# A change to a kernel

A Trainium2 kernel in raw Bass. Each change is traced through the code before it is run; then its result is given, and at the end why.

## The inputs

The reference program's inputs, by name, type and shape:

~~~text
L0_attn_x: float32 [16, 256, 128]
L0_attn_W_qkv: float32 [128, 384]
L0_attn_ln_gamma: float32 [8]
L0_attn_ln_beta: float32 [8]
L0_attn_W_proj: float32 [128, 128]
L0_attn_b_proj: float32 [128]
L0_ffn_Wqkv: float32 [6, 128, 3072]
L0_ffn_q_scale: float32 [6, 64]
L0_ffn_k_scale: float32 [6, 64]
L0_ffn_Wo: float32 [6, 1024, 128]
L0_ffn_ln_g: float32 [6, 128]
L0_ffn_ln_b: float32 [6, 128]
L0_ffn_W1: float32 [6, 128, 682]
L0_ffn_b1: float32 [6, 682]
L0_ffn_W2: float32 [6, 341, 128]
L0_ffn_b2: float32 [6, 128]
~~~

## The kernel

This version passes the check below. Parts that the changes do not touch are left out, as marked.

~~~python
import numpy as np
import concourse.bass as bass
from concourse import mybir
from contextlib import ExitStack
F32 = mybir.dt.float32
F32R = mybir.dt.float32r
I32 = mybir.dt.int32
ALU = mybir.AluOpType
ACT = mybir.ActivationFunctionType
AX = mybir.AxisListType
P = 128
SEQS, LEN, DM = 16, 256, 128
TOKENS = SEQS * LEN
BLOCKS = LEN // P
TILES = TOKENS // P
W1N, H1, DH1 = 64, 16, 8
DEPTH, HEADS, DH, WIN = 6, 16, 64, 32
INNER = HEADS * DH
PAIRS = HEADS // 2
UNIT = 512
KEYS = 2 * WIN
RING = 4
NBLOCKS = SEQS * BLOCKS
NORMS = 2 * HEADS + BLOCKS
QK_SCALE = 8.0
LN_EPS = 1e-5
HID = int(DM * 4 * 2 / 3)
# ... lines 28 to 32 left out
LN_IN_SCALE = 65536.0
HALF_LOG = 5.545177444479562
def consts():
    half = np.arange(0, DH, 2, dtype=np.float32)
# ... lines 37 to 42 left out
    scale = (base[None, :].astype(np.float32) ** power[:, None]).astype(np.float32)
    scale = np.concatenate([scale, scale], -1)
    sign = np.concatenate([-np.ones(DH // 2), np.ones(DH // 2)]).astype(np.float32)
    cos, sin = np.cos(freqs), np.sin(freqs)
    rot = np.stack([QK_SCALE * cos * scale, QK_SCALE * sin * scale * sign,
                    cos / scale, sin / scale * sign]).astype(np.float32)
    rot = rot.reshape(4, BLOCKS, P, DH).transpose(2, 0, 1, 3).copy()
    i, j = np.arange(P)[:, None], np.arange(KEYS)[None, :]
    seen = (i % WIN <= j) & (j <= i % WIN + WIN)
# ... lines 52 to 60 stand in the diff
    with ctx:
        def sb(name, shape, dt=F32):
            return ctx.enter_context(nc.sbuf_tensor(name, shape, dt))
        def sem(name):
            return ctx.enter_context(nc.semaphore(name))
        X1 = sb("X1", [P, TILES, DM])
# ... lines 67 to 77 stand in the diff
        wo_sb = sb("wo_sb", [P, PAIRS, DM])
        w1_raw = sb("w1_raw", [P, 2 * HID])
# ... lines 80 to 89 left out
        sq = sb("sq", [P, 2, INNER])
        ts = sb("ts", [P, 2, INNER])
        qk = sb("qk", [P, 2, 2, INNER])
# ... lines 93 to 96 left out
        qT = sb("qT", [P, PAIRS, 4, 2 * WIN])
        kT = sb("kT", [P, PAIRS, WIN + LEN])
        VA = sb("VA", [P, RING, INNER])
        VB = sb("VB", [P, RING, INNER])
        Sx = sb("Sx", [P, 2, PAIRS, 2, KEYS])
        mx = sb("mx", [P, 2, HEADS])
        den = sb("den", [P, 2, HEADS])
        rden = sb("rden", [P, 2, HEADS])
        PT = sb("PT", [P, PAIRS, P])
        oT = sb("oT", [P, PAIRS, P])
# ... lines 107 to 116 left out
        PA0, PA1, PB, PC = (ctx.enter_context(nc.psum_tensor(f"pair{i}", [P, 1024], F32)) for i in range(4))
        banks = [x[:, k * 512:(k + 1) * 512] for x in (PA0, PA1, PB, PC) for k in range(2)]
        STEP = {
            "q_done": 1, "k_done": 1, "v_done": 1, "squared": 2, "rotated": 2, "summed": 2, "guarded": 1, "ln_done": 1,
            "seeded": 1, "newton": 3, "normed": 1, "added": 2, "scaled": 2, "qkT_done": 2, "qkT_kept": 2, "s_done": 1,
# ... lines 122 to 124 left out
        PER_SEQ = {
            "xs_hi": 2, "xs_ready": 2, "turned": 1, "measured": 1, "averaged": 1, "centred": 1, "varied": 1, "xn_done": 1,
            "turned_back": 1, "x_kept": 1, "low_done": 1, "w1_done": 3, "gelu_done": 3, "gated": 3, "w2_done": 1, "x_done": 1,
# ... lines 128 to 140 stand in the diff
        ENGINES = 4
        PHASE_AHEAD = ENGINES + 1
        def meet(e, number):
            e.drain().then_inc(S["phase"], 1)
# ... lines 145 to 163 stand in the diff
        def rep(ap, n, inner):
            return ap.rearrange("p (o d) -> p o d", o=1).broadcast_to([P, n, inner])
        def h3(ap, d):
            return ap.rearrange("p (n d) -> p n d", d=d)
        V_ = nc.vector
        T_ = nc.tensor
        A_ = nc.scalar
        G_ = nc.gpsimd
        def mm(out, lhsT, rhs, start=True, stop=True, **k):
# ... lines 173 to 391 stand in the diff
            def at(self, t):
                self.t = t
                return self
            def times(self, n):
                if isinstance(self.turn, int):
                    return self.turn * n
                if n not in self.known:
                    self.known[n] = self.e.snap(self.turn * n)
# ... lines 400 to 424 left out
        def steps(e, step):
# ... lines 426 to 435 left out
        def project(pair, high, low, first):
# ... lines 437 to 449 left out
        def step_pe(e, pl):
# ... lines 451 to 454 left out
            if pl.has(0):
# ... lines 456 to 469 left out
                project(one, high, low, 0).then_inc(S["q_done"], 1)
# ... lines 471 to 494 left out
            if pl.has(3):
# ... lines 496 to 501 left out
                for a in range(PAIRS):
                    for w, values in enumerate((VB, VA)):
                        for pair in range(2):
                            for odd in range(2):
                                rows = slice(pair * KEYS, (pair + 1) * KEYS)
                                head = 2 * a + odd
                                to = pair * UNIT + a * KEYS + w * WIN
# ... lines 509 to 525 left out
            if q is not None:
# ... lines 527 to 533 left out
                for c, (lo, size) in enumerate(HTILE):
# ... lines 535 to 540 left out
                    for k in (1, 0):
                        at = slice(k * HID + lo, k * HID + lo + size)
                        to = bank[0:size, (1 - k) * LEN:(2 - k) * LEN]
# ... lines 544 to 579 left out
            if pl.has(1):
# ... lines 581 to 588 left out
                for a in range(PAIRS):
                    for pair in range(2):
                        for w in range(2):
                            key0 = bb * P + (2 * pair + w) * WIN
                            to = a * P + pair * KEYS
# ... lines 594 to 839 left out
        def step_pool(e, pl):
# ... lines 841 to 879 left out
            if pl.norms(0):
                e.wait_ge(S["seeded"], blocks(pl, "seeded", 0, 1))
                G_.tensor_tensor(rnt[:, :], ss[:, :], rn0[:, :], ALU.mult).then_inc(S["newton"], 1)
                e.wait_ge(S["newton"], blocks(pl, "newton", 0, 1))
                G_.tensor_tensor(rnt[:, :], rnt[:, :], rn0[:, :], ALU.mult).then_inc(S["newton"], 1)
                e.wait_ge(S["newton"], blocks(pl, "newton", 0, 2))
                apart(e)
                G_.tensor_scalar(rnt[:, :], rnt[:, :], -0.5, 1.5, ALU.mult, ALU.add).then_inc(S["newton"], 1)
# ... lines 888 to 892 left out
                G_.tensor_tensor(rn[:, now, :], rnt[:, :], rn0[:, :], ALU.mult).then_inc(S["normed"], 1)
        def step_sp(sp, pl):
            t, r, b = pl.t, pl.t % RING, pl.t % BLOCKS
            turn = pl.turn
            if not pl.last and t == DRAIN:
# ... lines 898 to 905 left out
                sp.dma_start(w1_raw[:, :], fw1[turn + 1, :, :]).then_inc(S["fw1_loaded"], 16)
# ... lines 907 to 924 left out
            if q is not None:
# ... lines 926 to 931 left out
                sp.dma_start(xf[0:64, q % 2, :], xT[0:64, at:at + LEN]).then_inc(S[f"xf{q % 2}"], 16)
                sp.dma_start(xf[64:P, q % 2, 1:LEN], xT[64:P, at:at + LEN - 1]).then_inc(S[f"xf{q % 2}"], 16)
            if pl.has(0):
                shift_values(sp, pl)
        def shift_values(sp, pl):
# ... lines 937 to 943 left out
            sp.dma_start(VB[WIN:P, r, :], VA[0:P - WIN, r, :]).then_inc(done, 16)
            if b == 1:
                sp.dma_start(VB[0:WIN, r, :], VA[P - WIN:P, r - 1, :]).then_inc(done, 16)
# ... lines 947 to 950 left out
        def finish(e, who):
            with e.Fori(0, GROUPS) as i:
                if who == "act":
                    e.wait_ge(S["o_t"], i + 1)
                    A_.activation(o_in, xT[:, bass.ds(i * GROUP, GROUP)], ACT.Copy).then_inc(S["o_copied"], 1)
                if who == "pe":
                    e.wait_ge(S["o_copied"], i + 1)
                    e.wait_ge(S["o_sum"], i + 1)
                    for t in range(NT):
                        last = tr(FT1[0][:, t * P:(t + 1) * P], o_in[:, t * P:(t + 1) * P])
                    last.then_inc(S["o_t"], 1)
                if who == "dve":
                    e.wait_ge(S["o_t"], i + 2)
                    V_.tensor_tensor(X1[:, bass.ds(i * NT, NT), :], X1[:, bass.ds(i * NT, NT), :],
                                     h3(FT1[0][:, :], P), ALU.add).then_inc(S["o_sum"], 1)
        def clear(dve):
            V_.memset(kT[:, :, 0:WIN], 0.0)
            V_.memset(qT[:, :, :, :], 0.0)
            for r in range(0, RING, BLOCKS):
                V_.memset(VB[0:WIN, r, :], 0.0)
            for x in (xs_h, xs_l):
                V_.memset(x[64:P, :, 0:1].bitcast(F32), 0.0)
            V_.memset(xf[64:P, :, 0:1], 0.0)
# ... lines 974 to 983 stand in the diff
            sp.dma_start(w2_sb[:, :, :].rearrange("p a b -> p (a b)"), fw2[0, :, :]).then_inc(S["w2_loaded"], 16)
# ... lines 985 to 988 left out
            sp.dma_start(w1_raw[:, :], fw1[0, :, :]).then_inc(S["fw1_loaded"], 16)
            steps(sp, step_sp)
            o = out.rearrange("(t p) d -> p t d", p=P)
            for i in range(GROUPS):
                sp.wait_ge(S["o_sum"], i + 2)
                sp.dma_start(o[:, i * NT:(i + 1) * NT, :], X1[:, i * NT:(i + 1) * NT, :]).then_inc(S["stored"], 16)
            sp.wait_ge(S["stored"], 16 * GROUPS)
# ... lines 996 to 1009 stand in the diff
            steps(pool, step_pool)
# ... lines 1011 to 1022 stand in the diff
                round_x(act, first, q)
            steps(act, step_act)
            meet(act, 2)
# ... lines 1026 to 1033 stand in the diff
            meet(dve, 2)
# ... lines 1035 to 1042 stand in the diff
            meet(pe, 2)
            finish(pe, "pe")
def kernel(L0_attn_x, L0_attn_W_qkv, L0_attn_ln_gamma, L0_attn_ln_beta, L0_attn_W_proj, L0_attn_b_proj, L0_ffn_Wqkv,
           L0_ffn_q_scale, L0_ffn_k_scale, L0_ffn_Wo, L0_ffn_ln_g, L0_ffn_ln_b, L0_ffn_W1, L0_ffn_b1, L0_ffn_W2,
           L0_ffn_b2):
    import concourse.bacc as bacc
# ... lines 1049 to 1056 stand in the diff
    vectors = np.zeros((DEPTH, P, 10), np.float32)
    vectors[:, :, 0], vectors[:, :, 1], vectors[:, :, 8] = a(L0_ffn_ln_g), a(L0_ffn_ln_b), a(L0_ffn_b2)
    for k in range(2):
        for j, (lo, size) in enumerate(HTILE):
            vectors[:, :size, 2 + 3 * k + j] = a(L0_ffn_b1)[:, k * HID + lo:k * HID + lo + size]
    c_rot, c_small = consts()
    w = a(L0_ffn_Wqkv)
    arrays = {
        "x_in": a(L0_attn_x).reshape(TOKENS, DM),
# ... lines 1066 to 1082 left out
~~~

## The check

Each version is built for the chip and then run in the instruction-level simulator with its race detector on. The run must end, and the outputs must be finite and agree with the reference within bounds. A version can fail by a data race, a semaphore race, a deadlock, NaN or inf, wrong values, a read of memory that it has not written, or a refusal by the build. The simulator fills memory that was never written with NaN and refuses most reads of bytes that still belong to an earlier tile. The race detector takes semaphore waits and drains, with what follows from them, as order. Queue order serves between TensorE's matmuls and transposes, except in the row-tile case below; on another engine it does not order a compute instruction's write after an earlier compute instruction's read, whatever the distance. It also counts as data races, when nothing orders them, two engines on one PSUM bank and 32-partition quadrant, reads included; two matmuls from different row tiles of one tiling mode into one bank and quadrant; and two Pool instructions in which different Q7 cores both read or both write the same 16 partitions, the cores being counted from each operand's start partition. A wait on an engine's compute instruction covers its earlier compute instructions. Most reads of SBUF or PSUM bytes last written under another tensor's name are refused, padding included.

## Change 1, to the kernel above

~~~diff
--- before.py
+++ after.py
@@ -52,9 +52,8 @@
     first = seen & ((i >= 2 * WIN) | (j >= WIN))
     mask = np.where(np.concatenate([first, seen, seen, seen], 1), 0.0, -NEG)
     ident = np.eye(P)
-    head_mask = (np.arange(P)[:, None] // DH1 == np.arange(H1)[None, :])
-    parity = (np.arange(P)[:, None] // W1N == (np.arange(P)[None, :] // DH1) % 2)
-    small = np.concatenate([mask, ident, head_mask, parity], 1).astype(np.float32)
+    own_head = (np.arange(P)[:, None] % W1N // DH1 == np.arange(H1 // 2)[None, :])
+    small = np.concatenate([mask, ident, own_head], 1).astype(np.float32)
     return rot.reshape(P, -1), small
 def build(nc, x_in, w_first, wqkv, wo, qkscale, fw1, fw2, vectors, c_rot, c_small, out):
     ctx = ExitStack()
@@ -67,11 +66,10 @@
         xT = sb("xT", [P, TOKENS])
         rot = sb("rot", [P, 4, BLOCKS, DH])
         MW = BLOCKS * 2 * KEYS
-        small = sb("small", [P, MW + P + H1 + P])
+        small = sb("small", [P, MW + P + H1 // 2])
         mask = small[:, 0:MW]
         ident = small[:, MW:MW + P]
-        head_mask = small[:, MW + P:MW + P + H1]
-        parity = small[:, MW + P + H1:]
+        own_head = small[:, MW + P:]
         wq_raw = sb("wq_raw", [P, 3 * INNER])
         wq_h = sb("wq_h", [P, 3 * INNER], F32R)
         wq_l = sb("wq_l", [P, 3 * INNER], F32R)
@@ -128,13 +126,21 @@
         }
         LOADS = ("wq_loaded", "qks_loaded", "wo_loaded", "fw1_loaded", "w2_loaded", "g_loaded", "b1_loaded", "b2_loaded")
         PARTS = ("wq_high", "wq_low_q", "wq_low_k", "wq_low_v", "tabled", "w1_high", "w1_ready")
-        S = {n: sem(n) for n in (*STEP, *PER_SEQ, *LOADS, *PARTS, "xf0", "xf1", "vb0", "vb1", "vb2", "vb3", "phase", "loaded",
-                                 "stored", "lane0", "lane1", "lane2", "lane3", "opened", "o_copied", "o_t", "o_sum", "zeroed",
+        ONCE = ("w_loaded", "c_loaded", "rot_loaded", "x_in0", "x_in1", "x_in2", "x_in3", "w_summed", "w_meant", "w_centred", "v_cleared")
+        FIRST = {
+            "a_stats": 1, "a_aggr": 1, "a_xn": 1, "a_xT_done": 1, "a_xT_kept": 1, "a_qkv_done": 1, "a_squared": 1, "a_v_kept": 2,
+            "a_summed": 1, "a_eps": 2, "a_ln": 1, "a_seed": 1, "a_newton": 3, "a_normed": 1, "a_biased": 1, "a_qkn": 1,
+            "a_qkT_done": 1, "a_q_kept": 1, "a_k_kept": 1, "a_spread": 1, "a_scored": 1, "a_maxed": 1, "a_shifted": 1,
+            "a_exp": 1, "a_pT_done": 1, "a_pT_kept": 1, "a_pv_done": 1, "a_inverse": 1, "a_divided": 1, "a_oT_done": 1,
+            "a_oT_kept": 1, "a_y_done": 1, "a_resid": 1, "a_stats2": 1, "a_aggr2": 1, "a_z": 1, "a_zT_done": 1, "a_zT_kept": 1,
+        }
+        S = {n: sem(n) for n in (*STEP, *PER_SEQ, *LOADS, *PARTS, *ONCE, *FIRST, "xf0", "xf1", "vb0", "vb1", "vb2", "vb3", "phase",
+                                 "stored", "opened", "o_copied", "o_t", "o_sum", "zeroed",
                                  "cleared", "waited")}
         def apart(e):
             e.sem_inc(S["waited"], 1)
         def give_ahead(e):
-            for n in ("lane0", "lane1", "lane2", "lane3", "o_t", "o_sum"):
+            for n in ("o_t", "o_sum"):
                 e.sem_inc(S[n], 1)
             e.sem_inc(S["phase"], PHASE_AHEAD)
             e.sem_inc(S["x_done"], SEQS)
@@ -145,19 +151,12 @@
             e.wait_ge(S["phase"], number * ENGINES + PHASE_AHEAD)
             apart(e)
         block = ctx.enter_context(nc.Block())
-        LANES = 4
         w_qkv = w1_raw[:, 0:3 * P]
         w_proj = w1_raw[:, 3 * P:4 * P]
         bias_out = w1_raw[:, 4 * P:5 * P]
-        gamma_beta = w1_raw[:, 5 * P:5 * P + 2 * DH1]
-        WIDE = H1 * W1N
+        gamma, beta = w1_raw[:, 5 * P:5 * P + 1], w1_raw[:, 5 * P + 1:5 * P + 2]
         flat = lambda x: (x.rearrange("p a b c -> p (a b c)") if len(x.shape) == 4
                           else x.rearrange("p a b -> p (a b)"))
-        lane_large = [(x[:, 0:2 * WIDE], x[:, 2 * WIDE:3 * WIDE], x[:, 3 * WIDE:4 * WIDE])
-                      for x in (flat(VA[:, :, :]), flat(VB[:, :, :]), flat(qk[:, :, :, :]))]
-        lane_large.append((flat(kT[:, :, :])[:, 0:2 * WIDE], flat(PT[:, :, :]), flat(oT[:, :, :])))
-        lane_small = [x[:, k, :] for x in (sq, ts) for k in range(2)]
-        lane_stats = flat(qT[:, :, :, :])
         vec_half = sb("vec_half", [P, 1])
         def bc(ap, n, inner):
             return ap.rearrange("p (n o) -> p n o", o=1).broadcast_to([P, n, inner])
@@ -173,219 +172,305 @@
             return T_.matmul(out, lhsT, rhs, start=start, stop=stop, **k)
         def tr(out, in_, idn=None):
             return T_.transpose(out, in_, ident if idn is None else idn)
-        STAGE1_STEPS = (
-            "statistics", "aggregate", "epsilon", "log", "seed", "newton1", "newton2", "newton3", "normalise",
-            "transpose", "keep", "keep_twice", "project", "values", "sums", "means", "centre", "squares",
-            "square_sums", "head_epsilon", "head_log", "head_seed", "head_newton1", "head_newton2", "head_newton3",
-            "head_normalise", "gamma", "beta", "transpose_qk", "keep_q", "spread_k0", "spread_k1", "scores",
-            "maximum0", "maximum1", "subtract0", "subtract1", "exp", "row_sums", "inverse_sums",
-            "transpose_p0", "keep_p0", "transpose_p1", "keep_p1", "weigh_values", "divide", "transpose_o", "keep_o",
-            "project_out", "add_bias", "residual", "statistics_2", "aggregate_2", "epsilon_2", "log_2", "seed_2",
-            "newton1_2", "newton2_2", "newton3_2", "normalise_2", "transpose_2", "keep_2")
-        N1 = len(STAGE1_STEPS)
-        class Lane:
-            def __init__(self, lane):
-                large, small_ = lane_large[lane], lane_small[lane]
-                self.number, self.done = lane, S[f"lane{lane}"]
-                self.a, self.b = self.pair = banks[2 * lane:2 * lane + 2]
-                self.kx = large[0].rearrange("p (w k) -> p w k", w=2)
-                self.s, self.p = large[1:]
-                self.pt = self.s
-                self.xn, self.xnT = self.p[:, 0:P], self.p[:, P:2 * P]
-                self.qk, self.qk2, self.sq = (self.p[:, 2 * P * k:2 * P * (k + 1)] for k in (1, 2, 3))
-                self.v = small_[:, 0:2 * P]
-                self.twice = small_[:, 2 * P:4 * P]
-                self.o, self.oT, self.z, self.qT = (small_[:, k * P:(k + 1) * P] for k in (4, 5, 6, 7))
-                st = lane_stats[:, lane * 144:(lane + 1) * 144]
-                self.st6, self.mv, self.mu, self.variance = st[:, 0:6], st[:, 6:8], st[:, 6:7], st[:, 7:8]
-                self.inverse, self.scratch = st[:, 8:9], st[:, 9:10]
-                self.head_mean, self.head_var, self.head_inv = (st[:, 16 + 32 * k:48 + 32 * k] for k in range(3))
-                self.rsum, self.rden = st[:, 112:128], st[:, 128:144]
-        lanes = [Lane(lane) for lane in range(LANES)]
-        NH = 2 * H1
-        HALVES = [slice(0, H1 // 2), slice(H1 // 2, H1)]
-        def stage1(e, engine):
-            with e.Fori(0, TILES // LANES) as i:
-                def before(step):
-                    return i * N1 + (STAGE1_STEPS.index(step) + 1)
-                engine(e, before, [e.snap(i * LANES + lane) for lane in range(LANES)])
-        def root_act(e, before, v, scratch, y, log, seed):
-            for L in lanes:
-                e.wait_ge(L.done, before(log))
-                A_.activation(scratch(L), v(L), ACT.Ln, scale=LN_IN_SCALE).then_inc(L.done, 1)
-            for L in lanes:
-                e.wait_ge(L.done, before(seed))
-                A_.activation(y(L), scratch(L), ACT.Exp, scale=-0.5, bias=vec_half[:, 0:1]).then_inc(L.done, 1)
-        def root_dve(e, before, v, scratch, y, steps):
-            for L in lanes:
-                e.wait_ge(L.done, before(steps[0]))
-                V_.scalar_tensor_tensor(scratch(L), v(L), -0.5, y(L), ALU.mult, ALU.mult).then_inc(L.done, 1)
-            for L in lanes:
-                e.wait_ge(L.done, before(steps[1]))
-                V_.tensor_tensor(scratch(L), scratch(L), y(L), ALU.mult).then_inc(L.done, 1)
-            for L in lanes:
-                e.wait_ge(L.done, before(steps[2]))
-                V_.scalar_tensor_tensor(y(L), scratch(L), 1.5, y(L), ALU.add, ALU.mult).then_inc(L.done, 1)
-        def layernorm_dve(e, before, tile, dst, suffix):
-            for L in lanes:
-                e.wait_ge(L.done, before("statistics" + suffix))
-                apart(e)
-                V_.bn_stats(L.st6, X1[:, tile[L.number], :]).then_inc(L.done, 1)
-            for L in lanes:
-                e.wait_ge(L.done, before("aggregate" + suffix))
-                apart(e)
-                V_.bn_aggr(L.mv, L.st6).then_inc(L.done, 1)
-            for L in lanes:
-                e.wait_ge(L.done, before("epsilon" + suffix))
-                V_.tensor_scalar(L.variance, L.variance, LN_EPS, None, ALU.add).then_inc(L.done, 1)
-            root_dve(e, before, lambda L: L.variance, lambda L: L.scratch, lambda L: L.inverse,
-                     ["newton%d%s" % (k, suffix) for k in (1, 2, 3)])
-            for L in lanes:
-                e.wait_ge(L.done, before("normalise" + suffix))
-                V_.tensor_scalar(dst(L), X1[:, tile[L.number], :], L.mu, L.inverse,
-                                 ALU.subtract, ALU.mult).then_inc(L.done, 1)
-        def stage1_dve(e, before, tile):
-            layernorm_dve(e, before, tile, lambda L: L.xn, "")
-            for L in lanes:
-                e.wait_ge(L.done, before("values"))
-                V_.tensor_tensor(h3(L.v, P), h3(L.b[:, 0:2 * P], P), rep(parity, 2, P), ALU.mult).then_inc(L.done, 1)
-            for L in lanes:
-                e.wait_ge(L.done, before("sums"))
-                V_.tensor_reduce(L.head_mean, h3(L.a[:, 0:2 * P], DH1), axis=AX.X, op=ALU.add).then_inc(L.done, 1)
-            for L in lanes:
-                e.wait_ge(L.done, before("means"))
-                V_.tensor_scalar(L.head_mean, L.head_mean, 1.0 / DH1, None, ALU.mult).then_inc(L.done, 1)
-            for L in lanes:
-                e.wait_ge(L.done, before("centre"))
-                V_.tensor_tensor(h3(L.qk, DH1), h3(L.a[:, 0:2 * P], DH1), bc(L.head_mean, NH, DH1),
-                                 ALU.subtract).then_inc(L.done, 1)
-            for L in lanes:
-                e.wait_ge(L.done, before("square_sums"))
-                V_.tensor_reduce(L.head_var, h3(L.sq, DH1), axis=AX.X, op=ALU.add).then_inc(L.done, 1)
-            for L in lanes:
-                e.wait_ge(L.done, before("head_epsilon"))
-                V_.tensor_scalar(L.head_var, L.head_var, 1.0 / DH1, LN_EPS, ALU.mult, ALU.add).then_inc(L.done, 1)
-            root_dve(e, before, lambda L: L.head_var, lambda L: L.head_mean, lambda L: L.head_inv,
-                     ["head_newton%d" % k for k in (1, 2, 3)])
-            for L in lanes:
-                e.wait_ge(L.done, before("head_normalise"))
-                V_.tensor_tensor(h3(L.qk2, DH1), h3(L.qk, DH1), bc(L.head_inv, NH, DH1), ALU.mult).then_inc(L.done, 1)
-            for L in lanes:
-                e.wait_ge(L.done, before("gamma"))
-                V_.tensor_tensor(h3(L.qk, DH1), h3(L.qk2, DH1), rep(gamma_beta[:, 0:DH1], NH, DH1),
-                                 ALU.mult).then_inc(L.done, 1)
-            for L in lanes:
-                e.wait_ge(L.done, before("beta"))
-                V_.tensor_tensor(h3(L.qk2, DH1), h3(L.qk, DH1), rep(gamma_beta[:, DH1:2 * DH1], NH, DH1),
-                                 ALU.add).then_inc(L.done, 1)
-            for w in range(2):
-                for L in lanes:
-                    e.wait_ge(L.done, before("spread_k%d" % w))
-                    V_.tensor_tensor(h3(L.kx[:, w, :], W1N), rep(L.a[:, w * W1N:(w + 1) * W1N], H1, W1N),
-                                     bc(head_mask, H1, W1N), ALU.mult).then_inc(L.done, 1)
-            for half, heads in enumerate(HALVES):
-                for L in lanes:
-                    e.wait_ge(L.done, before("maximum%d" % half))
-                    V_.tensor_reduce(L.rsum[:, heads], h3(L.pair[half][:, :], W1N), axis=AX.X,
-                                     op=ALU.max).then_inc(L.done, 1)
-            for half, heads in enumerate(HALVES):
-                for L in lanes:
-                    e.wait_ge(L.done, before("subtract%d" % half))
-                    V_.tensor_tensor(h3(L.s[:, half * UNIT:(half + 1) * UNIT], W1N), h3(L.pair[half][:, :], W1N),
-                                     bc(L.rsum[:, heads], H1 // 2, W1N), ALU.subtract).then_inc(L.done, 1)
-            for L in lanes:
-                e.wait_ge(L.done, before("row_sums"))
-                V_.tensor_reduce(L.rsum, h3(L.p, W1N), axis=AX.X, op=ALU.add).then_inc(L.done, 1)
-            for L in lanes:
-                e.wait_ge(L.done, before("inverse_sums"))
-                V_.reciprocal(L.rden, L.rsum).then_inc(L.done, 1)
-            for L in lanes:
-                e.wait_ge(L.done, before("divide"))
-                V_.tensor_tensor(h3(L.o, DH1), h3(L.a[:, 0:P], DH1), bc(L.rden, H1, DH1), ALU.mult).then_inc(L.done, 1)
-            for L in lanes:
-                e.wait_ge(L.done, before("residual"))
-                V_.tensor_tensor(X1[:, tile[L.number], :], L.a[:, 0:P], L.xn, ALU.add).then_inc(L.done, 1)
-            layernorm_dve(e, before, tile, lambda L: L.z, "_2")
-        def stage1_pool(e, before, tile):
-            for L in lanes:
-                e.wait_ge(L.done, before("add_bias"))
-                G_.tensor_tensor(L.xn, X1[:, tile[L.number], :], bias_out, ALU.add).then_inc(L.done, 1)
-        def stage1_act(e, before, tile):
-            root_act(e, before, lambda L: L.variance, lambda L: L.scratch, lambda L: L.inverse, "log", "seed")
-            for L in lanes:
-                e.wait_ge(L.done, before("keep"))
-                A_.activation(L.xnT, L.b[:, 0:P], ACT.Copy).then_inc(L.done, 1)
-            for L in lanes:
-                e.wait_ge(L.done, before("keep_twice"))
-                A_.activation(L.twice.rearrange("p (w r t) -> p w r t", w=2, r=2),
-                              L.b[:, 0:P].rearrange("p (w o t) -> p w o t", w=2, o=1)
-                              .broadcast_to([P, 2, 2, W1N]), ACT.Copy).then_inc(L.done, 1)
-            for L in lanes:
-                e.wait_ge(L.done, before("squares"))
-                A_.activation(L.sq, L.qk, ACT.Square).then_inc(L.done, 1)
-            root_act(e, before, lambda L: L.head_var, lambda L: L.head_mean, lambda L: L.head_inv, "head_log", "head_seed")
-            for L in lanes:
-                e.wait_ge(L.done, before("keep_q"))
-                A_.activation(L.qT, L.b[:, 0:P], ACT.Copy).then_inc(L.done, 1)
-            for L in lanes:
-                e.wait_ge(L.done, before("exp"))
-                A_.activation(L.p, L.s, ACT.Exp).then_inc(L.done, 1)
-            for half in range(2):
-                for L in lanes:
-                    e.wait_ge(L.done, before("keep_p%d" % half))
-                    A_.activation(L.pt[:, half * UNIT:(half + 1) * UNIT], L.pair[half][:, :],
-                                  ACT.Copy).then_inc(L.done, 1)
-            for L in lanes:
-                e.wait_ge(L.done, before("keep_o"))
-                A_.activation(L.oT, L.b[:, 0:P], ACT.Copy).then_inc(L.done, 1)
-            root_act(e, before, lambda L: L.variance, lambda L: L.scratch, lambda L: L.inverse, "log_2", "seed_2")
-            for L in lanes:
-                e.wait_ge(L.done, before("keep_2"))
-                A_.activation(xT[:, bass.ds(e.snap(tile[L.number] * P), P)], L.b[:, 0:P], ACT.Copy).then_inc(L.done, 1)
-        def stage1_pe(e, before, tile):
-            for L in lanes:
-                e.wait_ge(L.done, before("transpose"))
-                tr(L.b[:, 0:P], L.xn).then_inc(L.done, 1)
-            for L in lanes:
-                e.wait_ge(L.done, before("project"))
-                mm(L.a[:, 0:2 * P], L.xnT, w_qkv[:, 0:2 * P])
+        HALF1 = H1 // 2
+        WIDE1 = H1 * W1N
+        NV = DH1 + 1
+        NN = 2 * H1 + 2
+        V_RING = 6
+        own = flat(VB[:, :, :])
+        xn = own[:, 0:2 * P].rearrange("p (r c) -> p r c", r=2)
+        xnT = own[:, 2 * P:4 * P].rearrange("p (r c) -> p r c", r=2)
+        qkn = own[:, 4 * P:8 * P].rearrange("p (r c) -> p r c", r=2)
+        qT1 = own[:, 8 * P:10 * P].rearrange("p (r c) -> p r c", r=2)
+        z1 = own[:, 10 * P:12 * P].rearrange("p (r c) -> p r c", r=2)
+        sq1, kT1, o1, oT1 = own[:, 12 * P:14 * P], own[:, 14 * P:15 * P], own[:, 15 * P:16 * P], own[:, 16 * P:17 * P]
+        wc = flat(ts[:, :, :])[:, 0:2 * P]
+        w_mean = flat(ts[:, :, :])[:, 2 * P:2 * P + 2 * H1]
+        v1 = flat(VA[:, :, :])[:, 0:V_RING * 2 * H1 * NV].rearrange("p (r w c) -> p r w c", r=V_RING, w=2)
+        kx1 = flat(sq[:, :, :]).rearrange("p (r c) -> p r c", r=2)
+        sx1 = Sx[:, :, :, :, :].rearrange("p r a w k -> p r (a w k)")
+        pT1 = flat(PT[:, :, :])
+        st = flat(qk[:, :, :, :])
+        ss1, var1, ln1, y1, nt1 = st[:, 0:2 * H1], st[:, 40:40 + NN], st[:, 80:80 + NN], st[:, 120:120 + NN], st[:, 160:160 + NN]
+        rn1 = st[:, 200:280].rearrange("p (r c) -> p r c", r=2)
+        mv1 = st[:, 280:288].rearrange("p (r k c) -> p r k c", r=2, k=2)
+        st6, st6b = st[:, 288:294], st[:, 296:302]
+        mx1, rden1 = st[:, 304:304 + H1], st[:, 320:320 + H1]
+        B_S, B_PT, B_IN, B_OUT = PB, PA1, banks[6], banks[7]
+        xnT_b, qkT_b, zT_b = B_IN[:, 0:P], B_IN[:, P:3 * P], B_IN[:, 3 * P:4 * P]
+        o_b = B_OUT[:, 0:H1 * NV].rearrange("p (n d) -> p n d", d=NV)
+        oT_b, y_b = B_OUT[:, 2 * P:3 * P], B_OUT[:, 3 * P:4 * P]
+        def qkv_b(i):
+            return banks[i % 2]
+        def nth(name, i, k=None):
+            return FIRST[name] * i + (FIRST[name] if k is None else k)
+        def tile(i):
+            return 0 <= i < TILES
+        def norm(s):
+            return 0 <= s < TILES + 8
+        def first_stage(e, step):
+            for s in range(-1, TILES + 9):
+                step(e, s)
+        def prepare(dve):
+            V_.memset(v1[:, :, :, :], 0.0)
+            V_.memset(st[:, 0:336], 1.0)
+            ones = v1[:, :, :, :].rearrange("p r w (n d) -> p r w n d", d=2 * NV)
+            for r in range(V_RING):
+                V_.memset(ones[0:W1N, r, :, :, DH1], 1.0)
+                last = V_.memset(ones[W1N:P, r, :, :, NV + DH1], 1.0)
+            last.then_inc(S["v_cleared"], 1)
+            dve.wait_ge(S["w_loaded"], 16)
+            V_.tensor_reduce(w_mean, h3(w_qkv[:, 0:2 * P], DH1), axis=AX.X, op=ALU.add).then_inc(S["w_summed"], 1)
+            dve.wait_ge(S["w_summed"], 1)
+            V_.tensor_scalar(w_mean, w_mean, 1.0 / DH1, None, ALU.mult).then_inc(S["w_meant"], 1)
+            dve.wait_ge(S["w_meant"], 1)
+            V_.tensor_tensor(h3(wc, DH1), h3(w_qkv[:, 0:2 * P], DH1), bc(w_mean, 2 * H1, DH1), ALU.subtract).then_inc(S["w_centred"], 1)
+            dve.wait_ge(S["v_cleared"], 1)
+        def first_dve(e, s):
+            i = s - 7
+            if tile(i):
+                e.wait_ge(S["a_biased"], nth("a_biased", i))
+                e.wait_ge(S["a_y_done"], nth("a_y_done", i))
+                if tile(i + 1):
+                    e.wait_ge(S["a_pv_done"], nth("a_pv_done", i + 1))
+                V_.tensor_tensor(X1[:, i, :], y_b, X1[:, i, :], ALU.add).then_inc(S["a_resid"], 1)
+            if norm(s - 1):
+                e.wait_ge(S["a_eps"], nth("a_eps", s - 1))
+            i = s - 2
+            if tile(i):
+                e.wait_ge(S["a_squared"], nth("a_squared", i))
+                V_.tensor_reduce(ss1, h3(sq1, DH1), axis=AX.X, op=ALU.add).then_inc(S["a_summed"], 1)
+            i = s - 7
+            if tile(i):
+                e.wait_ge(S["a_resid"], nth("a_resid", i))
+                V_.bn_stats(st6b, X1[:, i, :]).then_inc(S["a_stats2"], 1)
+                e.wait_ge(S["a_stats2"], nth("a_stats2", i))
+                V_.bn_aggr(mv1[:, (s + 1) % 2, 1, :], st6b).then_inc(S["a_aggr2"], 1)
+            i = s - 4
+            if tile(i):
+                e.wait_ge(S["a_scored"], nth("a_scored", i))
+                V_.tensor_reduce(mx1, h3(B_S[:, :], W1N), axis=AX.X, op=ALU.max).then_inc(S["a_maxed"], 1)
+            i = s - 6
+            if tile(i):
+                e.wait_ge(S["a_pv_done"], nth("a_pv_done", i))
+                V_.reciprocal(rden1, o_b[:, :, DH1]).then_inc(S["a_inverse"], 1)
+                e.wait_ge(S["a_inverse"], nth("a_inverse", i))
+                if tile(i - 1):
+                    e.wait_ge(S["a_oT_done"], nth("a_oT_done", i - 1))
+                V_.tensor_tensor(h3(o1, DH1), o_b[:, :, 0:DH1], bc(rden1, H1, DH1), ALU.mult).then_inc(S["a_divided"], 1)
+            i = s - 4
+            if tile(i):
+                e.wait_ge(S["a_maxed"], nth("a_maxed", i))
+                if tile(i - 2):
+                    e.wait_ge(S["a_pT_done"], nth("a_pT_done", i - 2))
+                V_.tensor_tensor(h3(sx1[:, i % 2, :], W1N), h3(B_S[:, :], W1N), bc(mx1, H1, W1N),
+                                 ALU.subtract).then_inc(S["a_shifted"], 1)
+            i = s + 1
+            if tile(i):
+                if i % 8 == 0:
+                    e.wait_ge(S[f"x_in{i // 8}"], 16)
+                V_.bn_stats(st6, X1[:, i, :]).then_inc(S["a_stats"], 1)
+                e.wait_ge(S["a_stats"], nth("a_stats", i))
+                V_.bn_aggr(mv1[:, i % 2, 0, :], st6).then_inc(S["a_aggr"], 1)
+            if norm(s):
+                e.wait_ge(S["a_normed"], nth("a_normed", s))
+            i = s
+            if tile(i):
+                if tile(i - 2):
+                    e.wait_ge(S["a_xT_done"], nth("a_xT_done", i - 2))
+                V_.tensor_scalar(xn[:, i % 2, :], X1[:, i, :], mv1[:, s % 2, 0, 0:1], rn1[:, s % 2, 2 * H1:2 * H1 + 1],
+                                 ALU.subtract, ALU.mult).then_inc(S["a_xn"], 1)
+            i = s - 2
+            if tile(i):
+                e.wait_ge(S["a_v_kept"], nth("a_v_kept", i))
+                if tile(i - 2):
+                    e.wait_ge(S["a_qkT_done"], nth("a_qkT_done", i - 2))
+                V_.tensor_tensor(h3(qkn[:, i % 2, :], DH1), h3(qkv_b(i)[:, 0:2 * P], DH1), bc(rn1[:, s % 2, 0:2 * H1], 2 * H1, DH1),
+                                 ALU.mult).then_inc(S["a_qkn"], 1)
+            i = s - 8
+            if tile(i):
+                if tile(i - 2):
+                    e.wait_ge(S["a_zT_done"], nth("a_zT_done", i - 2))
+                V_.tensor_scalar(z1[:, i % 2, :], X1[:, i, :], mv1[:, s % 2, 1, 0:1], rn1[:, s % 2, 2 * H1 + 1:2 * H1 + 2],
+                                 ALU.subtract, ALU.mult).then_inc(S["a_z"], 1)
+        def first_pool(e, s):
+            if norm(s):
+                if tile(s - 2):
+                    e.wait_ge(S["a_summed"], nth("a_summed", s - 2))
+                if tile(s):
+                    e.wait_ge(S["a_aggr"], nth("a_aggr", s))
+                if tile(s - 8):
+                    e.wait_ge(S["a_aggr2"], nth("a_aggr2", s - 8))
+                G_.tensor_scalar(var1[:, 0:2 * H1], ss1, LN_EPS, None, ALU.add).then_inc(S["a_eps"], 1)
+                G_.tensor_scalar(var1[:, 2 * H1:NN], mv1[:, s % 2, :, 1], LN_EPS, None, ALU.add).then_inc(S["a_eps"], 1)
+            i = s - 1
+            if tile(i):
+                e.wait_ge(S["a_xn"], nth("a_xn", i))
+                G_.tensor_tensor(X1[:, i, :], X1[:, i, :], bias_out, ALU.add).then_inc(S["a_biased"], 1)
+            if norm(s):
+                e.wait_ge(S["a_seed"], nth("a_seed", s))
+                G_.tensor_tensor(nt1, var1, y1, ALU.mult).then_inc(S["a_newton"], 1)
+                e.wait_ge(S["a_newton"], nth("a_newton", s, 1))
+                G_.tensor_tensor(nt1, nt1, y1, ALU.mult).then_inc(S["a_newton"], 1)
+                e.wait_ge(S["a_newton"], nth("a_newton", s, 2))
+                G_.tensor_scalar(nt1, nt1, -0.5, 1.5, ALU.mult, ALU.add).then_inc(S["a_newton"], 1)
+                e.wait_ge(S["a_newton"], nth("a_newton", s, 3))
+                if tile(s - 2):
+                    e.wait_ge(S["a_xn"], nth("a_xn", s - 2))
+                if tile(s - 4):
+                    e.wait_ge(S["a_qkn"], nth("a_qkn", s - 4))
+                if tile(s - 10):
+                    e.wait_ge(S["a_z"], nth("a_z", s - 10))
+                G_.tensor_tensor(rn1[:, s % 2, 0:NN], nt1, y1, ALU.mult).then_inc(S["a_normed"], 1)
+            i = s - 3
+            if tile(i):
+                e.wait_ge(S["a_k_kept"], nth("a_k_kept", i))
+                if tile(i - 2):
+                    e.wait_ge(S["a_scored"], nth("a_scored", i - 2))
                 for w in range(2):
-                    last = mm(L.b[:, w * P:(w + 1) * P], L.twice[:, w * P:(w + 1) * P], w_qkv[:, 2 * P:3 * P])
-                last.then_inc(L.done, 1)
-            for L in lanes:
-                e.wait_ge(L.done, before("transpose_qk"))
-                tr(L.b[:, 0:P], L.qk2[:, 0:P])
-                tr(L.a[:, 0:P], L.qk2[:, P:2 * P]).then_inc(L.done, 1)
-            for L in lanes:
-                e.wait_ge(L.done, before("scores"))
+                    last = G_.tensor_tensor(h3(kx1[:, i % 2, w * UNIT:(w + 1) * UNIT], W1N),
+                                            rep(kT1[:, w * W1N:(w + 1) * W1N], HALF1, W1N), bc(own_head, HALF1, W1N), ALU.mult)
+                last.then_inc(S["a_spread"], 1)
+        def first_act(e, s):
+            i = s - 1
+            if tile(i):
+                e.wait_ge(S["a_xT_done"], nth("a_xT_done", i))
+                if tile(i - 2):
+                    e.wait_ge(S["a_qkv_done"], nth("a_qkv_done", i - 2))
+                A_.activation(xnT[:, i % 2, :], xnT_b, ACT.Copy).then_inc(S["a_xT_kept"], 1)
+            if norm(s):
+                e.wait_ge(S["a_eps"], nth("a_eps", s))
+                A_.activation(ln1, var1, ACT.Ln, scale=LN_IN_SCALE).then_inc(S["a_ln"], 1)
+                e.wait_ge(S["a_ln"], nth("a_ln", s))
+                if norm(s - 1):
+                    e.wait_ge(S["a_normed"], nth("a_normed", s - 1))
+                A_.activation(y1, ln1, ACT.Exp, scale=-0.5, bias=vec_half[:, 0:1]).then_inc(S["a_seed"], 1)
+            i = s - 5
+            if tile(i):
+                e.wait_ge(S["a_pT_done"], nth("a_pT_done", i))
+                if tile(i - 1):
+                    e.wait_ge(S["a_pv_done"], nth("a_pv_done", i - 1))
+                A_.activation(pT1, B_PT[:, :], ACT.Copy).then_inc(S["a_pT_kept"], 1)
+            i = s - 3
+            if tile(i):
+                e.wait_ge(S["a_qkT_done"], nth("a_qkT_done", i))
+                if tile(i - 1):
+                    e.wait_ge(S["a_spread"], nth("a_spread", i - 1))
+                A_.activation(kT1, qkT_b[:, P:2 * P], ACT.Identity, scale=gamma, bias=beta).then_inc(S["a_k_kept"], 1)
+                if tile(i - 2):
+                    e.wait_ge(S["a_scored"], nth("a_scored", i - 2))
+                A_.activation(qT1[:, i % 2, :], qkT_b[:, 0:P], ACT.Identity, scale=gamma, bias=beta).then_inc(S["a_q_kept"], 1)
+            i = s - 6
+            if tile(i):
+                e.wait_ge(S["a_oT_done"], nth("a_oT_done", i))
+                if tile(i - 1):
+                    e.wait_ge(S["a_y_done"], nth("a_y_done", i - 1))
+                A_.activation(oT1, oT_b, ACT.Copy).then_inc(S["a_oT_kept"], 1)
+            i = s - 4
+            if tile(i):
+                e.wait_ge(S["a_shifted"], nth("a_shifted", i))
+                A_.activation(sx1[:, i % 2, :], sx1[:, i % 2, :], ACT.Exp).then_inc(S["a_exp"], 1)
+            i = s - 1
+            if tile(i):
+                e.wait_ge(S["a_qkv_done"], nth("a_qkv_done", i))
+                if tile(i - 1):
+                    e.wait_ge(S["a_summed"], nth("a_summed", i - 1))
+                A_.activation(sq1, qkv_b(i)[:, 0:2 * P], ACT.Square, scale=float(DH1) ** -0.5).then_inc(S["a_squared"], 1)
+                if tile(i - V_RING):
+                    e.wait_ge(S["a_pv_done"], nth("a_pv_done", i - V_RING))
+                for odd in range(2):
+                    rows = slice(odd * W1N, (odd + 1) * W1N)
+                    new = qkv_b(i)[rows, 2 * P:4 * P].rearrange("p (w n h d) -> p w n h d", w=2, h=2, d=DH1)[:, :, :, odd, :]
+                    to = v1[rows, i % V_RING, :, :].rearrange("p w (n h d) -> p w n h d", h=2, d=NV)[:, :, :, odd, 0:DH1]
+                    A_.activation(to, new, ACT.Copy).then_inc(S["a_v_kept"], 1)
+            i = s - 9
+            if tile(i):
+                e.wait_ge(S["a_zT_done"], nth("a_zT_done", i))
+                A_.activation(xT[:, i * P:(i + 1) * P], zT_b, ACT.Copy).then_inc(S["a_zT_kept"], 1)
+        def first_pe(e, s):
+            i = s - 4
+            if tile(i):
+                e.wait_ge(S["a_spread"], nth("a_spread", i))
+                e.wait_ge(S["a_q_kept"], nth("a_q_kept", i))
+                if tile(i - 1):
+                    e.wait_ge(S["a_shifted"], nth("a_shifted", i - 1))
                 for w in range(2):
                     for half in range(2):
-                        last = mm(L.pair[half][w * W1N:(w + 1) * W1N, :], L.qT[:, w * W1N:(w + 1) * W1N],
-                                  L.kx[:, w, half * UNIT:(half + 1) * UNIT])
-                last.then_inc(L.done, 1)
-            for half in range(2):
-                for L in lanes:
-                    e.wait_ge(L.done, before("transpose_p%d" % half))
-                    for t in range(4):
-                        last = tr(L.pair[half][:, t * P:(t + 1) * P], L.p[:, (4 * half + t) * P:(4 * half + t + 1) * P])
-                    last.then_inc(L.done, 1)
-            for L in lanes:
-                e.wait_ge(L.done, before("weigh_values"))
-                for t in range(H1 // 2):
+                        rows = slice(half * W1N, (half + 1) * W1N)
+                        last = mm(B_S[w * W1N:(w + 1) * W1N, half * UNIT:(half + 1) * UNIT], qT1[rows, i % 2, w * W1N:(w + 1) * W1N],
+                                  kx1[rows, i % 2, w * UNIT:(w + 1) * UNIT])
+                last.then_inc(S["a_scored"], 1)
+            i = s - 1
+            if tile(i):
+                e.wait_ge(S["a_xn"], nth("a_xn", i))
+                if tile(s - 10):
+                    e.wait_ge(S["a_zT_kept"], nth("a_zT_kept", s - 10))
+                if tile(s - 4):
+                    e.wait_ge(S["a_q_kept"], nth("a_q_kept", s - 4))
+                tr(xnT_b, xn[:, i % 2, :]).then_inc(S["a_xT_done"], 1)
+            i = s - 5
+            if tile(i):
+                e.wait_ge(S["a_exp"], nth("a_exp", i))
+                if tile(i - 1):
+                    e.wait_ge(S["a_pT_kept"], nth("a_pT_kept", i - 1))
+                for a in range(HALF1):
+                    last = tr(B_PT[:, a * P:(a + 1) * P], sx1[:, i % 2, a * P:(a + 1) * P])
+                last.then_inc(S["a_pT_done"], 1)
+            i = s - 3
+            if tile(i):
+                e.wait_ge(S["a_qkn"], nth("a_qkn", i))
+                if tile(s - 1):
+                    e.wait_ge(S["a_xT_kept"], nth("a_xT_kept", s - 1))
+                elif tile(s - 10):
+                    e.wait_ge(S["a_zT_kept"], nth("a_zT_kept", s - 10))
+                if tile(i - 1):
+                    e.wait_ge(S["a_q_kept"], nth("a_q_kept", i - 1))
+                tr(qkT_b[:, 0:P], qkn[:, i % 2, 0:P])
+                tr(qkT_b[:, P:2 * P], qkn[:, i % 2, P:2 * P]).then_inc(S["a_qkT_done"], 1)
+            i = s - 6
+            if tile(i):
+                e.wait_ge(S["a_divided"], nth("a_divided", i))
+                if tile(i - 1):
+                    e.wait_ge(S["a_resid"], nth("a_resid", i - 1))
+                    e.wait_ge(S["a_oT_kept"], nth("a_oT_kept", i - 1))
+                tr(oT_b, o1).then_inc(S["a_oT_done"], 1)
+            i = s - 1
+            if tile(i):
+                e.wait_ge(S["a_xT_kept"], nth("a_xT_kept", i))
+                if tile(i - 2):
+                    e.wait_ge(S["a_qkn"], nth("a_qkn", i - 2))
+                    e.wait_ge(S["a_v_kept"], nth("a_v_kept", i - 2))
+                mm(qkv_b(i)[:, 0:2 * P], xnT[:, i % 2, :], wc)
+                for w in range(2):
+                    for copy in range(2):
+                        last = mm(qkv_b(i)[copy * W1N:(copy + 1) * W1N, (2 + w) * P:(3 + w) * P],
+                                  xnT[:, i % 2, w * W1N:(w + 1) * W1N], w_qkv[:, 2 * P:3 * P])
+                last.then_inc(S["a_qkv_done"], 1)
+            i = s - 9
+            if tile(i):
+                e.wait_ge(S["a_z"], nth("a_z", i))
+                if tile(s - 3):
+                    e.wait_ge(S["a_q_kept"], nth("a_q_kept", s - 3))
+                elif tile(i - 1):
+                    e.wait_ge(S["a_zT_kept"], nth("a_zT_kept", i - 1))
+                tr(zT_b, z1[:, i % 2, :]).then_inc(S["a_zT_done"], 1)
+            i = s - 6
+            if tile(i):
+                e.wait_ge(S["a_oT_kept"], nth("a_oT_kept", i))
+                mm(y_b, oT1, w_proj).then_inc(S["a_y_done"], 1)
+            i = s - 5
+            if tile(i):
+                e.wait_ge(S["a_pT_kept"], nth("a_pT_kept", i))
+                e.wait_ge(S["a_v_kept"], nth("a_v_kept", i))
+                if tile(i - 1):
+                    e.wait_ge(S["a_divided"], nth("a_divided", i - 1))
+                    e.wait_ge(S["a_oT_kept"], nth("a_oT_kept", i - 1))
+                for a in range(HALF1):
                     for w in range(2):
-                        last = mm(L.a[w * W1N:(w + 1) * W1N, t * 2 * DH1:(t + 1) * 2 * DH1],
-                                  L.pt[:, t * P + w * W1N:t * P + (w + 1) * W1N],
-                                  L.v[:, w * P + t * 2 * DH1:w * P + (t + 1) * 2 * DH1])
-                last.then_inc(L.done, 1)
-            for L in lanes:
-                e.wait_ge(L.done, before("transpose_o"))
-                tr(L.b[:, 0:P], L.o).then_inc(L.done, 1)
-            for L in lanes:
-                e.wait_ge(L.done, before("project_out"))
-                mm(L.a[:, 0:P], L.oT, w_proj).then_inc(L.done, 1)
-            for L in lanes:
-                e.wait_ge(L.done, before("transpose_2"))
-                tr(L.b[:, 0:P], L.z).then_inc(L.done, 1)
+                        last = mm(B_OUT[w * W1N:(w + 1) * W1N, a * 2 * NV:(a + 1) * 2 * NV],
+                                  pT1[:, a * P + w * W1N:a * P + (w + 1) * W1N],
+                                  v1[:, i % V_RING, w, a * 2 * NV:(a + 1) * 2 * NV])
+                last.then_inc(S["a_pv_done"], 1)
         class Place:
             def __init__(self, e, turn, last=False):
                 self.e, self.turn, self.last, self.known = e, turn, last, {}
@@ -974,10 +1059,14 @@
             V_.memset(ss[:, :], 1.0).then_inc(S["cleared"], 1)
         @block.sync
         def _(sp):
-            for dst, src in ((X1[:, :, :], x_in.rearrange("(t p) d -> p t d", p=P)), (small[:, :], c_small),
-                             (w1_raw[:, 0:w_first.shape[1]], w_first),
-                             (rot[:, :, :, :].rearrange("p a b c -> p (a b c)"), c_rot)):
-                sp.dma_start(dst, src).then_inc(S["loaded"], 16)
+            tiles_in = x_in.rearrange("(t p) d -> p t d", p=P)
+            sp.dma_start(X1[:, 0:8, :], tiles_in[:, 0:8, :]).then_inc(S["x_in0"], 16)
+            sp.dma_start(w1_raw[:, 0:w_first.shape[1]], w_first).then_inc(S["w_loaded"], 16)
+            sp.dma_start(small[:, :], c_small).then_inc(S["c_loaded"], 16)
+            sp.dma_start(X1[:, 8:16, :], tiles_in[:, 8:16, :]).then_inc(S["x_in1"], 16)
+            sp.dma_start(X1[:, 16:24, :], tiles_in[:, 16:24, :]).then_inc(S["x_in2"], 16)
+            sp.dma_start(X1[:, 24:32, :], tiles_in[:, 24:32, :]).then_inc(S["x_in3"], 16)
+            sp.dma_start(rot[:, :, :, :].rearrange("p a b c -> p (a b c)"), c_rot).then_inc(S["rot_loaded"], 16)
             sp.dma_start(wq_raw[:, :], wqkv[0, :, :]).then_inc(S["wq_loaded"], 16)
             sp.dma_start(qks[:, :, :].rearrange("p a b -> p (a b)"), qkscale[0, :, :]).then_inc(S["qks_loaded"], 16)
             sp.dma_start(wo_sb[:, :, :].rearrange("p a b -> p (a b)"), wo[0, :, :]).then_inc(S["wo_loaded"], 16)
@@ -996,14 +1085,16 @@
         @block.gpsimd
         def _(pool):
             give_ahead(pool)
-            pool.wait_ge(S["loaded"], 64)
             G_.memset(eps[:, :], LN_EPS)
             G_.memset(vec_half[:, :], HALF_LOG).then_inc(S["zeroed"], 1)
             first = Place(pool, 0).at(0)
+            pool.wait_ge(S["w_loaded"], 16)
+            pool.wait_ge(S["c_loaded"], 16)
+            first_stage(pool, first_pool)
+            pool.wait_ge(S["rot_loaded"], 16)
             tables(pool, first, 0, G_.tensor_tensor)
             for k in range(3):
                 rest_of_projection(pool, first, 0, k, G_.tensor_tensor)
-            stage1(pool, stage1_pool)
             meet(pool, 1)
             pool.wait_ge(S["cleared"], 1)
             rest_of_x(pool, first, 0)
@@ -1011,12 +1102,13 @@
             meet(pool, 2)
         @block.scalar
         def _(act):
-            act.wait_ge(S["loaded"], 64)
             act.wait_ge(S["zeroed"], 1)
             A_.preload_act_table_set("natural_log_exp_and_others")
             first = Place(act, 0).at(0)
+            act.wait_ge(S["w_loaded"], 16)
+            act.wait_ge(S["v_cleared"], 1)
+            first_stage(act, first_act)
             round_projections(act, first, 0)
-            stage1(act, stage1_act)
             meet(act, 1)
             act.wait_ge(S["cleared"], 1)
             for q in range(2):
@@ -1026,8 +1118,8 @@
             finish(act, "act")
         @block.vector
         def _(dve):
-            dve.wait_ge(S["loaded"], 64)
-            stage1(dve, stage1_dve)
+            prepare(dve)
+            first_stage(dve, first_dve)
             meet(dve, 1)
             clear(dve)
             steps(dve, step_dve)
@@ -1035,8 +1127,9 @@
             finish(dve, "dve")
         @block.tensor
         def _(pe):
-            pe.wait_ge(S["loaded"], 64)
-            stage1(pe, stage1_pe)
+            pe.wait_ge(S["c_loaded"], 16)
+            pe.wait_ge(S["w_centred"], 1)
+            first_stage(pe, first_pe)
             meet(pe, 1)
             pe.wait_ge(S["cleared"], 1)
             steps(pe, step_pe)
@@ -1049,8 +1142,8 @@
     from concourse.bass_utils import run_bass_kernel_spmd
     a = lambda x: np.ascontiguousarray(x)
     wide = lambda x: np.broadcast_to(a(x)[None, :], (P, x.shape[0]))
-    first = np.concatenate([a(L0_attn_W_qkv), a(L0_attn_W_proj), wide(L0_attn_b_proj), wide(L0_attn_ln_gamma),
-                            wide(L0_attn_ln_beta)], 1)
+    first = np.concatenate([a(L0_attn_W_qkv), a(L0_attn_W_proj), wide(L0_attn_b_proj),
+                            np.tile(a(L0_attn_ln_gamma), H1)[:, None], np.tile(a(L0_attn_ln_beta), H1)[:, None]], 1)
     scales = np.stack([a(L0_ffn_q_scale), a(L0_ffn_k_scale)], 1).reshape(DEPTH, 1, 2 * DH)
     w2 = np.zeros((DEPTH, 3 * P, DM), np.float32)
     w2[:, :HID] = a(L0_ffn_W2)
~~~

### Trace

1. Diff, in order.
- `consts`, `small`: `own_head` [P, 8] replaces two masks.
- Semaphores: `ONCE` and `FIRST` are added, lanes removed; `give_ahead` keeps `o_t`, `o_sum`, `phase`, `x_done`.
- Weights: gamma and beta become [P, 1] columns of `w1_raw`.
- The lane classes become views on VB, VA, ts, sq, Sx, PT and qk, with banks 0-7 reassigned.
- `prepare`: DVE clears `v1` and `st`, and centres the q/k weights.
- `first_dve`, `first_pool`, `first_act`, `first_pe`: an unrolled pipeline over s = -1..40.
- The loads are split by semaphore; the engine blocks call the new stages.

2. Loads. Does each first reader wait? Pool waits `w_loaded` and `c_loaded` (bias, `own_head`). ACT waits `w_loaded` (gamma, beta). PE waits `c_loaded` (ident) and `w_centred`. DVE waits `w_loaded`, and `x_in{i // 8}` at tiles 0, 8, 16, 24. Each semaphore gets one 16-increment DMA. These close.

3. Shapes. `small` is MW + 128 + 8 on both sides. `own_head` is p % 64 // 8 == column. `first` has 384 + 128 + 128 + 2 columns, so `w1_raw[:, 5 * P]` is gamma and the next column beta. `v1` uses 6·2·144 = 1728 of 4096 columns. `NN` = 34, `rn1` rows are 40 wide, and st ends at 336. All fit.

4. Banks 0/1, `qkv_b`. No two engines meet there.

5. Banks 4/5, scores. Row tile `half` writes bank 4 + half only, so different row tiles never share a bank; the Trainium skill (PSUM) says that those collide. PE waits `a_shifted`(i-1), and DVE reads after `a_scored`. Banks 2/3: PE waits `a_pT_kept`(i-1), ACT waits `a_pT_done`.

6. Bank 6. Could `tr(xnT_b)` for tile 1 at s=2 meet ACT reading tile 0? PE at s=1 already waited `a_xT_kept` for tile 0 before qkv. At s=4 it waits `a_q_kept`(0), and from s=10 also `a_zT_kept`. At s=33, `tile(32)` fails and the branch waits `a_zT_kept`(23). Closed.

7. Bank 7. At s=7 resid(0) waits `a_pv_done`(1), so PE has stopped writing. oT(1) then waits divided(1), resid(0) and oT_kept(0). y(1) waits oT_kept(1), and pv(2) waits divided(1). At s=38 there is no tile 32 and no later PE write. Closed.

8. Deadlock? DVE at s waits `a_normed`(s) after emitting summed(s-2). Pool needs eps(s), with aggr(s) from DVE's step s-1, and the seed, which waits normed(s-1). PE's score(s-4) needs `a_spread` and `a_q_kept` from the step before. pv at step s needs divided(s-6), which DVE emits before its `a_normed` wait. No cycle shows. The same guards serve at s=40, where norm(40) is false on DVE, Pool and ACT alike.

9. Same-engine reuse: is a buffer rewritten after its own engine's read without a wait? The check does not let queue order serve here outside TensorE.
- `mx1`: max(i) waits scored(i), and PE waited shifted(i-1). Closed.
- `rden1`: pv_done(i) follows divided(i-1). Closed.
- `nt1`: newton waits `a_seed`(s), and ACT's seed waited `a_normed`(s-1). Closed.
- `ln1`: eps(s) follows Pool's wait on seed(s-1). Closed.
- `st6b`: stats2(i) waits the own-engine `a_resid`(i), which covers the earlier aggr2(i-1). Closed.

10. `st6` is one buffer for every tile, without a slot index. The lines are `V_.bn_stats(st6, X1[:, i, :]).then_inc(S["a_stats"], 1)`, then `e.wait_ge(S["a_stats"], nth("a_stats", i))`, then `V_.bn_aggr(mv1[:, i % 2, 0, :], st6).then_inc(S["a_aggr"], 1)`.
At s=-1 DVE issues stats(0), waits a_stats ≥ 1 and issues aggr(0), which reads `st6`. norm(-1) is false, so the `a_normed` wait is skipped, and tile(-1) is false, so no xn is issued.
At s=0, resid needs tile(-7): skipped. norm(-1) is false: the `a_eps` wait is skipped. Tiles -2, -4, -6 and -7 skip their branches. Then i=1, and 1 % 8 is not 0, so there is no `x_in` wait. The next DVE instruction is stats(1), writing `st6` directly after aggr(0) read it.
Does any wait stand between? None: the only one nearby, a_stats ≥ 1, came before aggr(0).

11. Does it persist? At s=1 stats(2) must follow aggr(1), issued in s=0. The waits between are `a_normed`(0) and `a_eps`(0), and Pool behind them waited only `a_aggr` ≥ 1. aggr(1) is uncovered again. At s=2 `a_eps`(1) and `a_squared`(0) reach aggr(1), not aggr(2). From s=4 the wait on the own `a_maxed` of that step covers aggr(s). So only the fill of the pipeline is bare, which fits waits being inherited from later stages.

12. Does the hardware's DVE drain close step 10? The Trainium skill (VectorE) describes a flush between DVE ops but says it is no data-visibility fence for a same-engine dependency; and the check names only waits and explicit drains as order, denying a write after an earlier read "whatever the distance". It does not close.

13. `prepare` also writes the ones into `v1` after its zero memset with no wait between; whether that write pair counts is not stated. The later `v_cleared` wait covers both for the readers. Pool's two `kx1` writes go to disjoint columns with the same cores.

14. Values: the ones columns sit at 8 for rows 0-63 and 17 for rows 64-127, matching the parity of the V copies, so `o_b[:, :, DH1]` is the row sum. Centring the weights centres q and k per head. The arithmetic looks right.

15. Weighing: values, banks and loads hold on the printed lines. The `st6` overwrite at s=0 is unordered on every schedule and comes almost first in the run. The forecast is a data race on `st6` between `bn_aggr` of tile 0 and `bn_stats` of tile 1.

Verdict before the run: it fails with a data race (chance of passing: 14 in 100).

### Result

The version failed with a data race.

~~~text
RaceCondition: Single-core race (core 0)
WRITE(VA) without proper synchronization with prior op WRITE(VA) which is DVE instruction #1, but this WRITE is only synchronized with DVE instructions through #0.
Prior Instruction I-7914 : DVE Memset out=[dt.float32@VA_set:[[4096, 128], [1, 1728]]] mode=Const constant=0 
Current Instruction I-7916 : DVE Memset out=[dt.float32@VA_set+8:[[4096, 64], [18, 16]]] mode=Const constant=1065353216 
~~~

## Trying a fix

Step 13 noticed this pair: DVE #1 (I-7914) clears 1728 columns of VA, and I-7916 writes ones from VA+8, synchronized only through #0. The memsets need a DVE wait between them; ACT still awaits the ones. Step 10's bare `st6` overwrite also remains and needs `a_aggr` of the previous tile.

~~~diff
--- before.py
+++ after.py
@@ -214,5 +214,6 @@
         def prepare(dve):
             V_.memset(v1[:, :, :, :], 0.0)
-            V_.memset(st[:, 0:336], 1.0)
+            V_.memset(st[:, 0:336], 1.0).then_inc(S["v_cleared"], 1)
+            dve.wait_ge(S["v_cleared"], 1)
             ones = v1[:, :, :, :].rearrange("p r w (n d) -> p r w n d", d=2 * NV)
             for r in range(V_RING):
@@ -226,5 +227,5 @@
             dve.wait_ge(S["w_meant"], 1)
             V_.tensor_tensor(h3(wc, DH1), h3(w_qkv[:, 0:2 * P], DH1), bc(w_mean, 2 * H1, DH1), ALU.subtract).then_inc(S["w_centred"], 1)
-            dve.wait_ge(S["v_cleared"], 1)
+            dve.wait_ge(S["v_cleared"], 2)
         def first_dve(e, s):
             i = s - 7
@@ -270,4 +271,6 @@
                 if i % 8 == 0:
                     e.wait_ge(S[f"x_in{i // 8}"], 16)
+                if tile(i - 1):
+                    e.wait_ge(S["a_aggr"], nth("a_aggr", i - 1))
                 V_.bn_stats(st6, X1[:, i, :]).then_inc(S["a_stats"], 1)
                 e.wait_ge(S["a_stats"], nth("a_stats", i))
@@ -1107,5 +1110,5 @@
             first = Place(act, 0).at(0)
             act.wait_ge(S["w_loaded"], 16)
-            act.wait_ge(S["v_cleared"], 1)
+            act.wait_ge(S["v_cleared"], 2)
             first_stage(act, first_act)
             round_projections(act, first, 0)
~~~

The increment on the `st` memset also covers the earlier `v1` clear, so the ones follow both. The last ones memset raises `v_cleared` to 2, the count DVE and ACT now await. Each `bn_stats` into `st6` follows the previous `bn_aggr`. Both new waits are on instructions DVE has already issued, so no deadlock cycle arises. The other buffers recount as ordered; the remaining risk is a fault in later or left-out code. Chance of passing: 77 in 100.

The patched version passed the check.

The run confirms that nothing the check counts remains, though not on a chip. It cures the pair. The `a_aggr` wait closes step 10's overwrite, but no run tested that hunk alone. The first ones also wait for the clear of `st`, and `bn_stats` can no longer overlap the previous `bn_aggr` while the pipeline fills. Putting the first increment on the `v1` memset instead, with the `st` memset still after it, would spare the former, and two `st6` slots by tile parity the latter.

## Why change 1 failed

The deciding rule is the stated check: waits and drains, with what follows from them, give order, and between two compute instructions of one engine queue order alone serves only on TensorE, except in the row-tile case. The run shows that it applies to a write after a write. Before the change these memsets did not exist, and each lane step waited for its `before(...)` count on `L.done`.

Harm on a chip is unclear. The Trainium skill (VectorE) describes a flush between DVE operations and measured that one intervening operation removed stale reads, but those measurements are of reads after writes.

The trace in hindsight. The forecast outcome came by another pair: step 15 settled on `st6`, while the run stopped at the `v1` memsets in `prepare`, which execute earlier. Step 13 held the true pair and is false in "whether that write pair counts is not stated": the check gives order only to waits and drains outside TensorE. The `st6` finding of steps 10 and 11 holds on recount: stats(1) to stats(4), at s=0 to 3, follow an uncovered `bn_aggr`, and the own `a_maxed` wait covers from s=4. No run reported it. The patched version closes it with the new `a_aggr` wait for i - 1.

To carry over. When a setup block clears a buffer and then patches part of it on the same non-TensorE engine, look for a wait or a drain that orders the second write after the first before tracing the main loop; a later wait for the readers does not order the pair.
